# A change to a kernel

A Trainium2 kernel in raw Bass. Each change is traced through the code before it is run; then its result is given, and at the end why.

## The inputs

From the reference program:

~~~python
kernel_name = 'mk_decoder_postln_d1_seqx_r8_9555d8'
~~~

The reference program's inputs, by name, type and shape:

~~~text
x: float32 [4, 256, 256]
ctx_2048: float32 [4, 64, 256]
mask_BxS2_bk0: bool [4, 64]
L0_attn_Wq: float32 [256, 256]
L0_attn_Wk: float32 [256, 256]
L0_attn_Wv: float32 [256, 256]
L0_attn_Wo: float32 [256, 256]
L0_attn_gate: float32 [1, 16, 1, 1]
L0_xattn_norm_w: float32 [256]
L0_xattn_wq: float32 [256, 256]
L0_xattn_wk: float32 [256, 256]
L0_xattn_wv: float32 [256, 256]
L0_xattn_wo: float32 [256, 256]
L0_xattn_wg: float32 [256, 256]
L0_ffn_gate_w: float32 [64, 256]
L0_ffn_wg: float32 [64, 256, 96]
L0_ffn_wu: float32 [64, 256, 96]
L0_ffn_wd: float32 [64, 96, 256]
~~~

## The kernel

This version passes the check below. Parts that the changes do not touch are left out, as marked.

~~~python
from contextlib import ExitStack
import concourse.bass as bass
from concourse import mybir
import numpy as np
ALU = mybir.AluOpType
ACT = mybir.ActivationFunctionType
F32 = mybir.dt.float32
BF16 = mybir.dt.bfloat16
I32 = mybir.dt.int32
U8 = mybir.dt.uint8
AX = mybir.AxisListType
B, T, D = 4, 256, 256
P = 128
NT, NC = T // P, D // P
NH, HD = 16, 16
HC = NH // NC
HV = HD + 1
VW = 32
HG = P // VW
MEM = 64
E, TOPK, INNER, CAP = 64, 8, 96, 64
PAIRS = E // 2
RING = 8
LATE = 11
LATE_GRP = 4
GU_W, WD_W = 2 * 2 * NC * INNER, 2 * D
ROW = D + E
NTOK = B * T
TILES = NTOK // P
ROWS = NTOK + CAP
GRING = 6
YRING = 6
LAG = 5
CHAINS = 3
NEG = -1.0e30
GROUPS_Q = ((0, 3), (0, 2), (0, 1))
GROUPS_K = ((0, 1), (0, 1), (0, 1), (1, 2), (1, 2), (2, 3))
SPLIT_ROWS = 6 * HD
GRP = 8
W_NAMES = ("q", "k", "v", "o", "xq", "xg", "xo", "xk", "xv")
CONST = {}
# ... lines 42 to 46 left out
CONST_W = _at
PARAM_W = NH + NC
def build(nc, x_tok, x_feat, weights, router, params, ctx_feat, mask_row, mask_col, consts,
          wgu, wd, out):
    with ExitStack() as ctx:
        def sb(name, shape, dt=F32):
            return ctx.enter_context(nc.sbuf_tensor(name, shape, dt))
        def ps(name, shape, dt=F32):
            return ctx.enter_context(nc.psum_tensor(name, shape, dt))
        early = sb("early", [P, LATE * (GU_W + WD_W)])
        taken = [0]
        def carve(shape, dt=F32):
            n = int(np.prod(shape)) * (1 if dt == F32 else 2) // (1 if dt == F32 else 4)
            v = early[:, taken[0]:taken[0] + n]
            taken[0] += n
            assert taken[0] <= LATE * (GU_W + WD_W)
            names = " ".join("abcdef"[:len(shape)])
            v = v if dt == F32 else v.bitcast(dt)
            return v.rearrange(f"p ({names}) -> p {names}", **dict(zip("abcdef", shape)))
# ... lines 66 to 68 left out
        identb = sb("identb", [P, P], BF16)
# ... lines 70 to 84 left out
        memory = sb("memory", [P, NC, HC * HV])
        q_op = carve([NH, T], BF16)
        k_op = carve([NH, T], BF16)
        nmax = sb("nmax", [P, NH, NT])
        nmax_parts = sb("nmax_parts", [P, NT, 2, NH], BF16)
# ... lines 90 to 106 left out
        xn = sb("xn", [P, NT, D])
        xn_f = sb("xn_f", [P, NC, T])
        xq_f = sb("xq_f", [P, NC, T])
        ctx_sb = sb("ctx_sb", [P, NC, B, 2, MEM])
# ... lines 111 to 121 left out
        xp_t = sb("xp_t", [P, NT, NH // 2, P])
        sgate = sb("sgate", [P, NT, D])
        rsum = sb("rsum", [P, NT, NH])
        xatt = sb("xatt", [P, NT, D])
# ... lines 126 to 158 left out
        def place(p):
            if RING <= p < RING + LATE:
                return late_gu[:, p - RING], late_wd[:, p - RING]
            r = p if p < RING else (p - LATE) % RING
            return gu_sb[:, r], wd_sb[:, r]
        def loaded(p):
            if RING <= p < RING + LATE:
                g = (p - RING) // LATE_GRP
                return S["late"][g], 32 * (min((g + 1) * LATE_GRP, LATE) - g * LATE_GRP)
            n = p if p < RING else p - LATE
            return S["gu"][n % RING], 32 * (n // RING + 1)
        ACCS = 2 * CHAINS
        fin = early[:, 0:TILES * ACCS * D].rearrange("p (t f d) -> p t f d", t=TILES, f=ACCS)
        fin_base = [32 * len(range(t, PAIRS - LATE, RING)) for t in range(TILES)]
        SA = ps("SA", [P, 1024])
        SB = ps("SB", [P, 1024])
        O = ps("O", [P, 2, 512])
        M = ps("M", [P, 2, 512])
        slot = (SA, SB)
        part_d = nc.dram_tensor("part_d", [B, 2, 3, P, NC, T], BF16, kind="Internal").ap()
        row_d = nc.dram_tensor("row_d", [ROWS, ROW], F32, kind="Internal").ap()
        acc_d = [nc.dram_tensor(f"acc_d{c}", [2 * ROWS, D], F32, kind="Internal").ap() for c in range(CHAINS)]
        PER = dict(
            xf_in=16, xt_in=16, qk_mm=1, v_mm=1, rot=2, rope=2, v_ev=1, high=1, rest_r=1, mid=1, low=1, parts_out=16,
            op_in=16 * (len(GROUPS_Q) + len(GROUPS_K)), fmin=1, fexp=1, feat=1, kfeat_mm=1, kfeat_ev=1,
            mem_mm=1, memory=1, lin_mm=1, s1_mm=GRP, s1_max=GRP, nmax_hi=1, nmax_lo=1, nmax_mm=1, nmax_rows=4,
            s2_mm=GRP, s2_exp=GRP, av_mm=GRP, att_ev=2, att_mm=1, r_lin=2, r_att=2, mix=2, mixed=1, mixed_mm=1, mixed_ev=1, o_mm=1,
            res1=1, stats=4, mv=4, var=2, rstd=2, x1=2, sq=2, ssum=1, rinv=1, xn=2, xn_mm=1, xn_ev=2,
            xq_mm=1, xq_ev=1, gate_mm=1, gate_th=1, kblk=2, x_mm=2, xmax=2, xsub=2, xexp=2,
            xpt_mm=2, xpt_ev=2, xav_mm=2, rsum=2, xatt=1, xatt_mm=1, xatt_ev=1, xo_mm=1, ygate=1, res2=1,
            x2=2, x2_mm=1, x2_ev=1, lg_mm=1, lmax=1, eprob=2, top=2, tsum=1,
            trec=1, left=2, wraw=1, wrow=2, keys=2, keycol=1, keys_mm=1, keys_ev=1, first=CAP // 8, drop=CAP // 8,
            kept=1, row_out=32,
        )
        S = {n: ctx.enter_context(nc.semaphore(n)) for n in PER}
        for n in ("consts", "wqk_in", "wv_in", "w_in", "par_in", "ctx_in", "gates", "setup", "zeroed", "first_key", "vzero",
                  "zero_out", "maskf", "mbias", "xk_mm", "xk_ev", "xv_mm", "xv_ev", "xv_blk", "k_rows",
                  "slots", "tok_mm", "gt_mm", "xin", "gu_mm", "htanh",
                  "hgate", "hid", "hid_mm", "hid_ev", "wd_mm", "yw", "fadd", "fpool", "fstat", "fmv", "fvar",
                  "frstd", "fout", "stored", "passed"):
            S[n] = ctx.enter_context(nc.semaphore(n))
        S["gu"] = [ctx.enter_context(nc.semaphore(f"gu_in{r}")) for r in range(RING)]
        S["gath"] = [ctx.enter_context(nc.semaphore(f"gathered{r}")) for r in range(GRING)]
        S["late"] = [ctx.enter_context(nc.semaphore(f"late_in{r}")) for r in range(-(-LATE // LATE_GRP))]
        S["scat"] = [ctx.enter_context(nc.semaphore(f"scatter{c}")) for c in range(CHAINS)]
        SEEDED = dict(
            sync=("parts_out", "row_out"), gpsimd=("low",), scalar=("mixed_ev", "eprob"),
            vector=("x2", "xn", "feat", "nmax_lo", "drop", "kept", "ygate", "mix", "mixed", "res1", "keys_ev"),
            tensor=("x_mm", "s1_mm", "s2_mm", "av_mm", "lin_mm", "xn_mm", "gate_mm"))
        BASE = {n: 1 for names in SEEDED.values() for n in names}
        def seed(eng, names):
            for n in names:
                eng.sem_inc(S[n], 1)
        def need(eng, name, b, k=None):
            eng.wait_ge(S[name], b * PER[name] + (PER[name] if k is None else k) + BASE.get(name, 0))
            if eng is nc.sync:
                passed(eng, "passed")
        def prev(eng, name, b):
            eng.wait_ge(S[name], b * PER[name] + BASE[name])
            if eng is nc.sync:
                passed(eng, "passed")
        def passed(eng, which="passed"):
            eng.sem_inc(S[which], 1)
        def pipelined(eng, iteration):
            iteration(None, None, 0)
            iteration(0, None, 1)
            with eng.Fori(1, B - 1) as a:
                iteration(a, a - 1, a + 1)
            iteration(B - 1, B - 2, None)
            iteration(None, B - 1, None)
        def load_pair(eng, p):
            gu_p, wd_p = place(p)
            sem, _ = loaded(p)
            eng.dma_start(gu_p, wgu[p]).then_inc(sem, 16)
            eng.dma_start(wd_p, wd[p]).then_inc(sem, 16)
        block = ctx.enter_context(nc.Block())
        @block.sync
        def _(sp):
# ... lines 237 to 246 left out
            def iteration(a, b, c):
# ... lines 248 to 250 left out
                if c is not None:
# ... lines 252 to 257 left out
                    prev(sp, "s2_mm", c)
                    for op, w, groups in ((q_op, 0, GROUPS_Q), (k_op, 1, GROUPS_K)):
                        at = 0
                        for lo, hi in groups:
# ... lines 262 to 268 left out
                    if a is None:
                        sp.wait_ge(S["zeroed"], 1)
                        sp.dma_start(row_d[NTOK:ROWS, :], zeros[0:CAP, 0:ROW]).then_inc(S["zero_out"], 16)
                        for n in range(CHAINS):
                            sp.dma_start(acc_d[n].rearrange("(p r) d -> p r d", p=P),
                                         zeros[:, 0:D].unsqueeze(1).broadcast_to([P, 2 * ROWS // P, D])
                                         ).then_inc(S["zero_out"], 16)
                if a is not None and b is None:
# ... lines 277 to 320 left out
            def norm_scale(b, ln):
                need(pool, "mv", b, NT * ln)
                if ln == 2:
                    need(pool, "x1", b)
                else:
                    prev(pool, "x2", b)
                passed(pool)
                nc.gpsimd.tensor_scalar(rstd[:], mv[:, :, 1], 1e-5, None, ALU.add).then_inc(S["var"], 1)
                need(pool, "var", b, ln)
                nc.gpsimd.tensor_tensor(rstd[:], rstd[:], mhalf[:, 0:NT], ALU.pow).then_inc(S["rstd"], 1)
# ... lines 331 to 358 left out
            def gather(p):
                if p >= GRING:
                    pool.wait_ge(S["hid"], 2 * (p - GRING + 1))
                nc.gpsimd.indirect_dma_start(gath[:, p % GRING, :], None, row_d,
                                             bass.IndirectOffsetOnAxis(ap=idx_in[:, p:p + 1], axis=0)).then_inc(S["gath"][p % GRING], 16)
            def scatter(p):
                pool.wait_ge(S["yw"], p + 1)
                if p >= CHAINS:
                    pool.wait_ge(S["scat"][p % CHAINS], 16 * (p // CHAINS))
                nc.gpsimd.indirect_dma_start(acc_d[p % CHAINS], bass.IndirectOffsetOnAxis(ap=idx_out[:, p:p + 1], axis=0),
                                             yw[:, p % YRING, :], None, bounds_check=2 * ROWS - 1, oob_is_err=True,
                                             compute_op=ALU.add).then_inc(S["scat"][p % CHAINS], 16)
# ... lines 371 to 375 left out
            def final_half(t):
                pool.wait_ge(S["gu"][t], fin_base[t] + 16 * CHAINS)
                by_two = fin[:, t].rearrange("p (c h) d -> p c h d", h=2)
                nc.gpsimd.tensor_tensor(by_two[:, 1:, 0], by_two[:, 1:, 0], by_two[:, 1:, 1], ALU.add).then_inc(S["fpool"], 1)
# ... lines 380 to 389 left out
        def _(act):
# ... lines 391 to 395 left out
            act.wait_ge(S["par_in"], 16)
            nc.scalar.activation(gate_tmp[:], par[:, 0:NH], ACT.Exp, scale=-1.0).then_inc(S["gates"], 1)
            def setup():
                act.wait_ge(S["xk_mm"], 1)
                nc.scalar.activation(xk_f[:].rearrange("p c b m -> p (c b m)"), M[:, 0, :], ACT.Copy).then_inc(S["xk_ev"], 1)
                nc.scalar.activation(k_op[SPLIT_ROWS:P],
                                     con[SPLIT_ROWS:P, CONST["place_of_row"]].unsqueeze(2).broadcast_to([32, NH, T]),
                                     ACT.Copy).then_inc(S["k_rows"], 1)
                nc.scalar.activation(identb[:], ident, ACT.Copy).then_inc(S["k_rows"], 1)
            def iteration(a, b, c):
                def exp_group(g):
                    need(act, "s2_mm", a, g + 1)
                    if g >= 2:
                        need(act, "av_mm", a, g - 1)
                    nc.scalar.activation(probs[:, g % 2].rearrange("p a k t -> p (a k t)"), slot[g % 2][:], ACT.Exp,
                                         scale=HD ** -0.5).then_inc(S["s2_exp"], 1)
                def features_exp():
                    need(act, "fmin", c)
                    nc.scalar.activation(rot_a[:], rot_a[:], ACT.Exp).then_inc(S["fexp"], 1)
                def high_part():
                    need(act, "rope", c)
                    prev(act, "parts_out", c)
                    nc.scalar.activation(parts[:, :, 0], qk[:], ACT.Copy).then_inc(S["high"], 1)
                def middle_part():
                    need(act, "rest_r", c)
                    nc.scalar.activation(parts[:, :, 1], rest[:], ACT.Copy).then_inc(S["mid"], 1)
                def context_turned(t):
                    need(act, "xpt_mm", b, t + 1)
                    nc.scalar.activation(xp_t[:, t].rearrange("p j q -> p (j q)"), M[:].rearrange("p a c -> p (a c)"),
                                         ACT.Copy).then_inc(S["xpt_ev"], 1)
                def context_out():
                    need(act, "xatt_mm", b)
                    nc.scalar.activation(xatt_f[:].rearrange("p c t -> p (c t)"), M[:, 0, :], ACT.Copy).then_inc(S["xatt_ev"], 1)
                def router_rows():
                    need(act, "x2_mm", b)
                    nc.scalar.activation(x2_f[:].rearrange("p c t -> p (c t)"), M[:, 0, :], ACT.Copy).then_inc(S["x2_ev"], 1)
                def router_exp():
                    need(act, "lmax", b)
                    for t in range(NT):
                        nc.scalar.activation(eprob[:, t], M[:, 1, t * E:(t + 1) * E], ACT.Exp,
                                             bias=lmax[:, t:t + 1]).then_inc(S["eprob"], 1)
                if b is not None:
                    for t in range(NT):
                        need(act, "x1", b, t + 1)
                        nc.scalar.activation(sq[:, t], x1[:, t], ACT.Square, accum_out=ssum[:, t:t + 1]).then_inc(S["sq"], 1)
                    need(act, "xn_mm", b)
                    for n in range(NC):
                        nc.scalar.activation(xn_f[:, n], M[:, 0, n * T:(n + 1) * T], ACT.Copy,
                                             scale=par[:, NH + n:NH + n + 1]).then_inc(S["xn_ev"], 1)
                    need(act, "xq_mm", b)
                    nc.scalar.activation(xq_f[:].rearrange("p c t -> p (c t)"), M[:, 1, :], ACT.Copy).then_inc(S["xq_ev"], 1)
                    need(act, "gate_mm", b)
                    prev(act, "ygate", b)
                    nc.scalar.activation(sgate[:].rearrange("p t d -> p (t d)"), M[:, 0, :], ACT.Tanh, scale=0.5
                                         ).then_inc(S["gate_th"], 1)
                    for t in range(NT):
                        need(act, "xsub", b, t + 1)
                        nc.scalar.activation(xp[:, t], xp[:, t], ACT.Exp, scale=HD ** -0.5).then_inc(S["xexp"], 1)
                    context_turned(0)
                if a is not None:
                    need(act, "nmax_mm", a)
                    for i in range(4):
                        nc.scalar.activation(q_op[SPLIT_ROWS:P, 4 * i:4 * i + 4],
                                             SA[0:32, 0:512].bitcast(BF16)[:, 0:T].unsqueeze(1).broadcast_to([32, 4, T]),
                                             ACT.Copy).then_inc(S["nmax_rows"], 1)
                    exp_group(0)
                if b is not None:
                    context_turned(1)
                if a is not None:
                    exp_group(1)
                if c is not None:
                    high_part()
                if a is not None:
                    exp_group(2)
                if c is not None:
                    features_exp()
                if a is not None:
                    exp_group(3)
                if c is not None:
                    middle_part()
                if a is not None:
                    exp_group(4)
                if b is not None:
                    context_out()
                if a is not None:
                    exp_group(5)
                    exp_group(6)
                    exp_group(7)
                    for i in range(2):
                        need(act, "av_mm", a)
                        nc.scalar.activation(att_f[:, 2 * i:2 * i + 2].rearrange("p g t -> p (g t)"), O[:, i, :],
                                             ACT.Copy).then_inc(S["att_ev"], 1)
                if b is not None:
                    router_rows()
                if c is not None:
                    need(act, "v_mm", c)
# ... lines 492 to 499 left out
                if a is not None:
                    need(act, "mixed_mm", a)
                    nc.scalar.activation(mixed_f[:].rearrange("p c t -> p (c t)"), SB[:, 0:512], ACT.Copy).then_inc(S["mixed_ev"], 1)
                if b is not None:
                    router_exp()
            pipelined(act, iteration)
            for i in range(PAIRS + 3):
                if 1 <= i <= PAIRS:
                    p = i - 1
                    act.wait_ge(S["gu_mm"], p + 1)
                    if p >= 2:
                        act.wait_ge(S["hgate"], p - 1)
                    nc.scalar.activation(htanh[:, p % 2, :], M[:, p % 2, 0:INNER], ACT.Tanh, scale=0.5).then_inc(S["htanh"], 1)
                if 2 <= i <= PAIRS + 1:
                    p = i - 2
# ... lines 515 to 518 left out
                if i >= 3:
                    p = i - 3
                    act.wait_ge(S["wd_mm"], p + 1)
                    if p >= YRING:
                        act.wait_ge(S["scat"][(p - YRING) % CHAINS], 16 * ((p - YRING) // CHAINS + 1))
                    nc.scalar.activation(yw[:, p % YRING, :], slot[p % 2][:, 0:D], ACT.Copy, scale=0.5).then_inc(S["yw"], 1)
        @block.vector
        def _(dve):
# ... lines 527 to 529 left out
            def setup():
# ... lines 531 to 537 left out
                nc.vector.tensor_copy(maskf[:], maskc[:]).then_inc(S["maskf"], 1)
                nc.vector.tensor_scalar(mbias[:], maskr[:].unsqueeze(2).broadcast_to([1, B, HC, MEM]), -1.0, -NEG,
                                        ALU.add, ALU.mult).then_inc(S["mbias"], 1)
                dve.wait_ge(S["maskf"], 1)
                nc.vector.tensor_copy(xv_m[:, :, :, HD:HV], maskf[:].unsqueeze(2).unsqueeze(3).broadcast_to([P, B, NH, 1])
                                      ).then_inc(S["xv_ev"], 1)
                for b in range(B):
                    if b % 2 == 0:
                        dve.wait_ge(S["xv_mm"], b // 2 + 1)
                    nc.vector.tensor_scalar(xv_m[:, b, :, 0:HD],
                                            SB[:, b * D:(b + 1) * D].rearrange("p (h d) -> p h d", h=NH),
                                            maskf[:, b:b + 1], None, ALU.mult).then_inc(S["xv_ev"], 1)
                dve.wait_ge(S["xv_ev"], 1 + B)
# ... lines 551 to 555 left out
            def statistics(b, ln):
                need(dve, f"res{ln}", b)
                for t in range(NT):
                    nc.vector.bn_stats(stats[:, t], res[:, t]).then_inc(S["stats"], 1)
                need(dve, "stats", b, NT * ln)
                passed(dve, "passed")
                for t in range(NT):
                    nc.vector.bn_aggr(mv[:, t], stats[:, t]).then_inc(S["mv"], 1)
            def normalized(b, ln, dst, x_sem):
                need(dve, "mv", b, NT * ln)
                need(dve, "rstd", b, ln)
                for t in range(NT):
                    nc.vector.tensor_scalar(dst[:, t, 0:D], res[:, t], mv[:, t, 0:1], rstd[:, t:t + 1],
                                            ALU.subtract, ALU.mult).then_inc(S[x_sem], 1)
            def scores_less_max(b, t):
                need(dve, "x_mm", b, t + 1)
                sc = M[:].rearrange("p a c -> p (a c)").rearrange("p (h m) -> p h m", m=MEM)
                nc.vector.tensor_reduce(xmax[:, t], sc, AX.X, ALU.max).then_inc(S["xmax"], 1)
                need(dve, "xmax", b, t + 1)
                nc.vector.tensor_tensor(xp[:, t], sc, xmax[:, t].unsqueeze(2).broadcast_to([P, NH, MEM]),
                                        ALU.subtract).then_inc(S["xsub"], 1)
# ... lines 577 to 590 left out
            def iteration(a, b, c):
                def score_max(g):
                    need(dve, "s1_mm", a, g + 1)
                    nc.vector.tensor_reduce(nmax[:, 2 * g:2 * g + 2, :].rearrange("p h t -> p (h t)"),
                                            slot[g % 2][:].rearrange("p (n k) -> p n k", k=T), AX.X, ALU.max,
                                            negate=True).then_inc(S["s1_max"], 1)
                def rotate():
                    need(dve, "qk_mm", c)
                    prev(dve, "feat", c)
                    src = O[:].rearrange("p a (c t) -> p (a c) t", c=NC)
                    nc.vector.tensor_tensor(rot_a[:].rearrange("p a c t -> p (a c) t"), src,
                                            cos.unsqueeze(1).broadcast_to([P, 2 * NC, T]), ALU.mult).then_inc(S["rot"], 1)
                    nc.vector.tensor_tensor(rot_b[:].rearrange("p a c t -> p (a c) t"), src,
                                            sin.unsqueeze(1).broadcast_to([P, 2 * NC, T]), ALU.mult).then_inc(S["rot"], 1)
                    need(dve, "rot", c)
                    prev(dve, "low", c)
                    nc.vector.tensor_tensor(qk[:, :, 0], rot_a[:, :, 0], rot_b[:, :, 1], ALU.subtract).then_inc(S["rope"], 1)
                    nc.vector.tensor_tensor(qk[:, :, 1], rot_a[:, :, 1], rot_b[:, :, 0], ALU.add).then_inc(S["rope"], 1)
                    need(dve, "rope", c)
                    nc.vector.tensor_scalar(rot_a[:], qk[:], 0.0, None, ALU.min).then_inc(S["fmin"], 1)
                def features():
                    need(dve, "fexp", c)
                    prev(dve, "lin_mm", c)
                    nc.vector.scalar_tensor_tensor(feat[:].rearrange("p a c t -> p (a c t)"),
                                                   qk[:].rearrange("p a c t -> p (a c t)"), 0.0,
                                                   rot_a[:].rearrange("p a c t -> p (a c t)"), ALU.max, ALU.add
                                                   ).then_inc(S["feat"], 1)
                def memory_heads():
                    need(dve, "mem_mm", c)
                    nc.vector.tensor_tensor(
                        memory[:].rearrange("p c (h v) -> p c h v", v=HV),
                        O[:, 0, 0:NC * HC * HV].rearrange("p (c h v) -> p c h v", c=NC, h=HC),
                        con[:, CONST["head_of_row"]].unsqueeze(1).unsqueeze(3).broadcast_to([P, NC, HC, HV]), ALU.mult
                    ).then_inc(S["memory"], 1)
                def memory_out():
                    need(dve, "lin_mm", c)
                    lin = O[:, :, 0:NH * HV].rearrange("p t (h v) -> p t h v", v=HV)
                    nc.vector.reciprocal(r_lin[:], lin[:, :, :, HD]).then_inc(S["r_lin"], 1)
                    need(dve, "r_lin", c, 1)
                    nc.vector.tensor_tensor(r_lin[:], r_lin[:], gate_mem[:].unsqueeze(1).broadcast_to([P, NT, NH]),
                                            ALU.mult).then_inc(S["r_lin"], 1)
                    need(dve, "r_lin", c)
                    nc.vector.tensor_tensor(mix_a[:], lin[:, :, :, 0:HD], r_lin[:].unsqueeze(3).broadcast_to([P, NT, NH, HD]),
                                            ALU.mult).then_inc(S["mix"], 1)
                def context_out():
                    need(dve, "xav_mm", b)
                    xo = M[:, :, 0:NH * HV].rearrange("p t (h v) -> p t h v", v=HV)
                    nc.vector.tensor_scalar(rsum[:], xo[:, :, :, HD], 1e-30, None, ALU.max).then_inc(S["rsum"], 1)
                    need(dve, "rsum", b, 1)
                    nc.vector.reciprocal(rsum[:], rsum[:]).then_inc(S["rsum"], 1)
                    need(dve, "rsum", b)
                    nc.vector.tensor_tensor(xatt[:].rearrange("p t (h d) -> p t h d", h=NH), xo[:, :, :, 0:HD],
                                            rsum[:].unsqueeze(3).broadcast_to([P, NT, NH, HD]), ALU.mult).then_inc(S["xatt"], 1)
                def second_norm():
                    need(dve, "xo_mm", b)
                    nc.vector.scalar_tensor_tensor(ygate[:].rearrange("p t d -> p (t d)"), sgate[:].rearrange("p t d -> p (t d)"),
                                                   1.0, M[:, 1, :], ALU.add, ALU.mult).then_inc(S["ygate"], 1)
                    need(dve, "ygate", b)
                    nc.vector.scalar_tensor_tensor(res[:].rearrange("p t d -> p (t d)"), ygate[:].rearrange("p t d -> p (t d)"),
                                                   0.5, x1[:].rearrange("p t d -> p (t d)"), ALU.mult, ALU.add
                                                   ).then_inc(S["res2"], 1)
                    prev(dve, "row_out", b)
                    statistics(b, 2)
                    normalized(b, 2, row, "x2")
                def router_max():
                    need(dve, "lg_mm", b)
                    nc.vector.tensor_reduce(lmax[:], M[:, 1, 0:NT * E].rearrange("p (t e) -> p t e", e=E), AX.X, ALU.max,
                                            negate=True).then_inc(S["lmax"], 1)
# ... lines 659 to 684 left out
                def candidates():
                    need(dve, "keys_mm", b)
                    need(dve, "drop", b)
                    nc.vector.tensor_copy(cand[:, CAP:], M[0:E, 1, 256:512]).then_inc(S["keys_ev"], 1)
                def mix():
                    need(dve, "att_mm", a)
                    att = SA[:].rearrange("p (t h v) -> p t h v", t=NT, v=VW)
                    nc.vector.reciprocal(r_att[:], att[:, :, :, HD]).then_inc(S["r_att"], 1)
                    need(dve, "r_att", a, 1)
                    nc.vector.tensor_tensor(r_att[:], r_att[:], gate_att[:].unsqueeze(1).broadcast_to([P, NT, NH]),
                                            ALU.mult).then_inc(S["r_att"], 1)
                    need(dve, "r_att", a)
                    nc.vector.tensor_tensor(mix_b[:], att[:, :, :, 0:HD], r_att[:].unsqueeze(3).broadcast_to([P, NT, NH, HD]),
                                            ALU.mult).then_inc(S["mix"], 1)
                    need(dve, "mix", a)
                    nc.vector.tensor_tensor(mixed[:].rearrange("p t d -> p (t d)"), mix_a[:].rearrange("p t h d -> p (t h d)"),
                                            mix_b[:].rearrange("p t h d -> p (t h d)"), ALU.add).then_inc(S["mixed"], 1)
                if b is not None:
                    need(dve, "o_mm", b)
                    need(dve, "xt_in", b)
                    nc.vector.tensor_tensor(res[:].rearrange("p t d -> p (t d)"), SB[:, 512:1024],
                                            xt[:].rearrange("p t d -> p (t d)"), ALU.add).then_inc(S["res1"], 1)
                    statistics(b, 1)
# ... lines 708 to 719 left out
                    for g in range(2, 5):
                        score_max(g)
                if b is not None:
                    scores_less_max(b, 0)
                if a is not None:
                    score_max(5)
                if b is not None:
                    scores_less_max(b, 1)
                if a is not None:
                    for g in range(6, GRP):
                        score_max(g)
                    need(dve, "s1_max", a)
                    prev(dve, "nmax_lo", a)
                    by_t = nmax[:].rearrange("p h t -> p t h")
                    nc.vector.tensor_copy(nmax_parts[:, :, 0, :], by_t).then_inc(S["nmax_hi"], 1)
                    need(dve, "nmax_hi", a)
                    nc.vector.tensor_tensor(nmax_parts[:, :, 1, :], by_t, nmax_parts[:, :, 0, :], ALU.subtract
                                            ).then_inc(S["nmax_lo"], 1)
                if c is not None:
                    rotate()
                if b is not None:
                    dve.wait_ge(S["setup"], 4)
                    choose(b, range(CAP // 8 if c is not None else 5))
                if c is not None:
                    features()
                if b is not None:
                    context_out()
                    if c is None:
                        choose(b, range(5, CAP // 8))
                    second_norm()
                if c is not None and a is None:
                    setup()
                if a is not None:
                    mix()
                if b is not None:
                    router_max()
                if c is not None:
# ... lines 757 to 771 left out
            for e in range(2):
                r = slice(e * CAP, (e + 1) * CAP)
                src = SB[r, 0:E].rearrange("p (j e) -> p j e", e=2)[:, :, e]
                nc.vector.tensor_copy(idx_in[r], src).then_inc(S["slots"], 1)
                nc.vector.tensor_scalar(idx_out[r], src, float(e * ROWS), None, ALU.add).then_inc(S["slots"], 1)
# ... lines 777 to 809 left out
            for t in range(TILES):
# ... lines 811 to 814 left out
                nc.vector.tensor_scalar(fin[:, t, 0], fin[:, t, 0], mv[:, t % 2, 0:1], rstd[:, t % 2:t % 2 + 1],
                                        ALU.subtract, ALU.mult).then_inc(S["fout"], 1)
        @block.tensor
        def _(pe):
            seed(pe, SEEDED["tensor"])
            def mm(o, l, r, start=True, stop=True):
                return nc.tensor.matmul(o, l, r, start=start, stop=stop)
            def setup():
                pe.wait_ge(S["ctx_in"], 48)
# ... lines 824 to 829 left out
                for b in range(B):
                    for c in range(NC):
                        i = mm(SB[:, b * D:(b + 1) * D], ctx_sb[:, c, b], w_sb["xv"][:, c], c == 0, c == NC - 1)
                    if b % 2:
                        i.then_inc(S["xv_mm"], 1)
            def project(dst, wname, src):
                for o in range(NC):
                    for c in range(NC):
                        i = mm(dst[:, o * T:(o + 1) * T], w_sb[wname][:, c, o * P:(o + 1) * P], src[:, c, :], c == 0, c == NC - 1)
                return i
            def project_tok(dst, wname, src):
                for t in range(NT):
                    for c in range(NC):
                        i = mm(dst[:, t * D:(t + 1) * D], src[:, c, t * P:(t + 1) * P], w_sb[wname][:, c], c == 0, c == NC - 1)
                return i
            def turn(dst, src):
                for t in range(NT):
                    for c in range(NC):
                        i = nc.tensor.transpose(dst[:, c * T + t * P:c * T + (t + 1) * P], src[:, t, c * P:(c + 1) * P], ident)
                return i
            def iteration(a, b, c):
                def first(g):
                    if g == 0:
                        need(pe, "op_in", a)
                        prev(pe, "mix", a)
                        prev(pe, "res1", a)
                        if b is None:
                            pe.wait_ge(S["xv_ev"], 1 + B)
                    if g >= 2:
                        need(pe, "s1_max", a, g - 1)
                    for n in range(2 * NT):
                        j, t = 2 * g + n // NT, n % NT
                        i = mm(slot[g % 2][:, n * T:(n + 1) * T], q_op[0:SPLIT_ROWS, j, t * P:(t + 1) * P],
                               k_op[0:SPLIT_ROWS, j, :])
                    i.then_inc(S["s1_mm"], 1)
                def maxima_turned():
                    need(pe, "nmax_lo", a)
                    if b is None:
                        pe.wait_ge(S["k_rows"], 2)
                    for t in range(NT):
                        i = nc.tensor.transpose(SA[0:32, 0:512].bitcast(BF16)[:, t * P:(t + 1) * P],
                                                nmax_parts[:, t].rearrange("p s h -> p (s h)"), identb[:])
                    i.then_inc(S["nmax_mm"], 1)
                def second(g):
                    if g < 2:
                        need(pe, "s1_max", a)
                    else:
                        need(pe, "s2_exp", a, g - 1)
                    need(pe, "nmax_rows", a)
                    for i in range(2):
                        for k in range(NT):
                            n = i * NT + k
                            m = mm(slot[g % 2][:, n * T:(n + 1) * T], k_op[:, 2 * g + i, k * P:(k + 1) * P], q_op[:, 2 * g + i, :])
                    m.then_inc(S["s2_mm"], 1)
                def weighted(g):
                    if g == 0:
                        need(pe, "mix", a, 1)
                        if c is not None:
                            need(pe, "rot", c)
                    need(pe, "s2_exp", a, g + 1)
                    for i in range(2):
                        h = head_of(2 * g + i)
                        r, q = h % HG, h // HG
                        for k in range(NT):
                            m = mm(O[r * VW:(r + 1) * VW, q // 2, (q % 2) * T:(q % 2 + 1) * T], vaug[:, k, h, :],
                                   probs[:, g % 2, i, k, :], k == 0, k == NT - 1)
                    m.then_inc(S["av_mm"], 1)
                def queries_keys():
                    need(pe, "xf_in", c)
                    if a is not None:
                        need(pe, "mix", a, 1)
                    project(O[:, 0, :], "q", xf)
                    project(O[:, 1, :], "k", xf).then_inc(S["qk_mm"], 1)
                def values():
                    if a is not None:
                        need(pe, "att_ev", a)
                    else:
                        need(pe, "rot", c)
                        pe.wait_ge(S["wv_in"], 16)
                    project_tok(O[:, 0, :], "v", xf).then_inc(S["v_mm"], 1)
                def key_features():
                    need(pe, "feat", c)
                    if a is None:
                        pe.wait_ge(S["consts"], 16)
                    for t in range(NT):
                        for n in range(NC):
                            i = nc.tensor.transpose(O[:, 1, t * D + n * P:t * D + (n + 1) * P], feat[:, 1, n, t * P:(t + 1) * P], ident)
                    i.then_inc(S["kfeat_mm"], 1)
                def memory_products():
                    need(pe, "v_ev", c)
                    need(pe, "kfeat_ev", c)
                    for n in range(NC):
                        for t in range(NT):
                            i = mm(O[:, 0, n * HC * HV:(n + 1) * HC * HV], kfeat_tok[:, t, n * P:(n + 1) * P],
                                   vaug[:, t, n * HC:(n + 1) * HC, 0:HV], t == 0, t == NT - 1)
                    i.then_inc(S["mem_mm"], 1)
                def memory_read():
                    need(pe, "memory", c)
                    for t in range(NT):
                        for n in range(NC):
                            i = mm(O[:, t, n * HC * HV:(n + 1) * HC * HV], feat[:, 0, n, t * P:(t + 1) * P], memory[:, n])
                    i.then_inc(S["lin_mm"], 1)
                def context_scores(t):
                    need(pe, "kblk", b)
                    if t == 0:
                        need(pe, "xq_ev", b)
                        need(pe, "gate_th", b)
                    else:
                        need(pe, "xsub", b, t)
                    for n in range(NC):
                        mm(M[:, n, :], xq_f[:, n, t * P:(t + 1) * P], xk_blk[:, n], True, False)
                        i = mm(M[:, n, :], ones_row[:], mbias[:, bass.ds(b, 1)].rearrange("o b h m -> o (b h m)"), False, True)
                    i.then_inc(S["x_mm"], 1)
                def context_turned(t):
                    need(pe, "xexp", b, t + 1)
                    if t == 0:
                        need(pe, "xsub", b)
                    else:
                        need(pe, "xpt_ev", b, t)
                    for j in range(NH // 2):
                        i = nc.tensor.transpose(M[:, j // 4, (j % 4) * P:(j % 4 + 1) * P],
                                                xp[:, t, 2 * j:2 * j + 2, :].rearrange("p h m -> p (h m)"), ident)
                    i.then_inc(S["xpt_mm"], 1)
                def context_weighted(t):
                    need(pe, "xpt_ev", b)
                    for j in range(NH // 2):
                        i = mm(M[:, t, 2 * j * HV:(2 * j + 2) * HV], xp_t[:, t, j, :],
                               xv_blk[:, bass.ds(b, 1), j].rearrange("p b e v -> p (b e v)"))
                    i.then_inc(S["xav_mm"], 1)
                def context_out(step):
                    if step == 0:
                        need(pe, "xatt", b)
                        turn(M[:, 0, :], xatt).then_inc(S["xatt_mm"], 1)
                    else:
                        need(pe, "xatt_ev", b)
                        project_tok(M[:, 1, :], "xo", xatt_f).then_inc(S["xo_mm"], 1)
                def router_rows():
                    need(pe, "x2", b)
                    turn(M[:, 0, :], row).then_inc(S["x2_mm"], 1)
                def router_scores():
                    need(pe, "x2_ev", b)
                    for t in range(NT):
                        for n in range(NC):
                            i = mm(M[:, 1, t * E:(t + 1) * E], x2_f[:, n, t * P:(t + 1) * P], router_sb[:, n], n == 0, n == NC - 1)
                    i.then_inc(S["lg_mm"], 1)
                def router_keys():
                    need(pe, "keys", b)
                    passed(pe)
                    for t in range(NT):
                        i = nc.tensor.transpose(M[0:E, 1, 256 + t * P:256 + (t + 1) * P], keys[:, t], ident)
                    i.then_inc(S["keys_mm"], 1)
                if a is not None:
                    first(0)
                    first(1)
                    first(2)
                if b is not None:
                    pe.wait_ge(S["setup"], 4)
                    pe.wait_ge(S["xk_ev"], 1)
                    pe.wait_ge(S["mbias"], 1)
                    pe.wait_ge(S["xv_blk"], 2)
                    need(pe, "xn", b)
                    prev(pe, "eprob", b)
                    prev(pe, "keys_ev", b)
                    turn(M[:, 0, :], xn).then_inc(S["xn_mm"], 1)
                if a is not None:
                    first(3)
                if b is not None:
                    need(pe, "xn_ev", b)
                    project(M[:, 1, :], "xq", xn_f).then_inc(S["xq_mm"], 1)
                    project_tok(M[:, 0, :], "xg", xn_f).then_inc(S["gate_mm"], 1)
                if a is not None:
                    first(4)
                if b is not None:
                    context_scores(0)
                if a is not None:
                    first(5)
                if b is not None:
                    context_scores(1)
                if c is not None:
                    queries_keys()
                if a is not None:
                    first(6)
                    first(7)
                if b is not None:
                    context_turned(0)
                if a is not None:
                    maxima_turned()
                if b is not None:
                    context_turned(1)
                if a is not None:
                    second(0)
                    second(1)
                    weighted(0)
                if b is not None:
                    context_weighted(0)
                if a is not None:
                    second(2)
                    weighted(1)
                if b is not None:
                    context_weighted(1)
                if a is not None:
                    second(3)
                    weighted(2)
                    second(4)
                    weighted(3)
                if b is not None:
                    context_out(0)
                if a is not None:
                    second(5)
                    weighted(4)
                if b is not None:
                    context_out(1)
                if a is not None:
                    second(6)
                    weighted(5)
                    second(7)
                    weighted(6)
                    weighted(7)
                if b is not None:
                    router_rows()
                if a is not None:
                    for t in range(NT):
                        for n in range(NH // HG):
                            need(pe, "att_ev", a, n // 2 + 1)
                            i = nc.tensor.transpose(SA[:, t * 512 + n * P:t * 512 + (n + 1) * P], att_f[:, n, t * P:(t + 1) * P], ident)
                    i.then_inc(S["att_mm"], 1)
                if c is not None:
                    values()
                    key_features()
                if b is not None:
                    router_scores()
                if a is not None:
                    need(pe, "mixed", a)
                    turn(SB[:, 0:512], mixed).then_inc(S["mixed_mm"], 1)
                if c is not None:
                    memory_products()
                if a is not None:
                    need(pe, "mixed_ev", a)
                    project_tok(SB[:, 512:1024], "o", mixed_f).then_inc(S["o_mm"], 1)
                if c is not None and a is None:
                    setup()
                if c is not None:
                    memory_read()
                if b is not None:
                    router_keys()
            pe.wait_ge(S["wqk_in"], 32)
            pipelined(pe, iteration)
            pe.wait_ge(S["slots"], 4)
            nc.tensor.transpose(SB[:, 0:E], tokd[:].rearrange("e a c -> e (a c)"), ident[0:E, 0:E]).then_inc(S["tok_mm"], 1)
            pe.wait_ge(S["slots"], 8)
            for i in range(PAIRS + 3):
                if i < PAIRS:
# ... lines 1082 to 1084 left out
                    for c in range(NC):
                        m = nc.tensor.transpose(O[:, i % 2, c * P:(c + 1) * P], gath[:, i % GRING, c * P:(c + 1) * P], ident)
                    m.then_inc(S["gt_mm"], 1)
                if 1 <= i <= PAIRS:
# ... lines 1089 to 1099 left out
                if 2 <= i <= PAIRS + 1:
                    p = i - 2
                    pe.wait_ge(S["hid"], 2 * (p + 1))
                    if p >= 2:
                        pe.wait_ge(S["hid_ev"], p - 1)
                    nc.tensor.transpose(slot[p % 2][0:INNER, 512:512 + P], hid[:, p % 2, :], ident).then_inc(S["hid_mm"], 1)
                if i >= 3:
                    p = i - 3
# ... lines 1108 to 1114 left out
def head_of(j):
    return (j % NC) * HC + j // NC
_IN = ["x_tok", "x_feat", "weights", "router", "params", "ctx_feat", "mask_row", "mask_col", "consts",
       "wgu", "wd"]
def lay_out(i):
# ... lines 1120 to 1125 left out
    ws = {"q": np.asarray(i["L0_attn_Wq"])[perm].T, "k": np.asarray(i["L0_attn_Wk"])[perm].T,
          "v": np.asarray(i["L0_attn_Wv"]).T, "o": np.asarray(i["L0_attn_Wo"]).T,
          "xq": np.asarray(i["L0_xattn_wq"]).T, "xk": np.asarray(i["L0_xattn_wk"]).T, "xv": np.asarray(i["L0_xattn_wv"]).T,
          "xo": np.asarray(i["L0_xattn_wo"]).T, "xg": np.asarray(i["L0_xattn_wg"]).T}
    a["weights"] = np.stack([ws[n].reshape(NC, P, D).transpose(1, 0, 2) for n in W_NAMES])
    a["router"] = np.asarray(i["L0_ffn_gate_w"]).T.reshape(NC, P, E).transpose(1, 0, 2)
    gate = np.broadcast_to(np.asarray(i["L0_attn_gate"]).reshape(1, NH), (P, NH))
    a["params"] = np.concatenate([gate, np.asarray(i["L0_xattn_norm_w"]).reshape(NC, P).T], 1)
    c = np.asarray(i["ctx_2048"]).transpose(2, 0, 1).reshape(NC, P, B, 1, MEM).transpose(1, 0, 2, 3, 4)
    a["ctx_feat"] = np.broadcast_to(c, (P, NC, B, 2, MEM))
    m = np.asarray(i["mask_BxS2_bk0"])
    a["mask_row"] = m[None]
# ... lines 1138 to 1155 left out
def kernel(**inputs):
    import concourse.bacc as bacc
    from concourse.bass_utils import run_bass_kernel_spmd
    nc = bacc.Bacc("TRN2", target_bir_lowering=False, num_devices=1)
    arrays = lay_out(inputs)
    args = [nc.dram_tensor(n, a.shape, mybir.dt.from_np(a.dtype), kind="ExternalInput").ap() for n, a in arrays.items()]
    out = nc.dram_tensor("out", (NTOK // P, P, D), F32, kind="ExternalOutput").ap()
    build(nc, *args, out)
    r = run_bass_kernel_spmd(nc, [arrays], core_ids=[0])
    return r.results[0]["out"].reshape(B, T, D)
~~~

## The check

Each version is built for the chip and then run in the instruction-level simulator with its race detector on. The run must end, and the outputs must be finite and agree with the reference within bounds. A version can fail by a data race, a semaphore race, a deadlock, NaN or inf, wrong values, a read of memory that it has not written, or a refusal by the build. The simulator fills memory that was never written with NaN and refuses most reads of bytes that still belong to an earlier tile.

## Change 1, to the kernel above

~~~diff
--- before.py
+++ after.py
@@ -181,7 +181,7 @@
         PER = dict(
             xf_in=16, xt_in=16, qk_mm=1, v_mm=1, rot=2, rope=2, v_ev=1, high=1, rest_r=1, mid=1, low=1, parts_out=16,
             op_in=16 * (len(GROUPS_Q) + len(GROUPS_K)), fmin=1, fexp=1, feat=1, kfeat_mm=1, kfeat_ev=1,
-            mem_mm=1, memory=1, lin_mm=1, s1_mm=GRP, s1_max=GRP, nmax_hi=1, nmax_lo=1, nmax_mm=1, nmax_rows=4,
+            mem_mm=1, memory=1, lin_mm=1, s1_mm=GRP, s1_max=GRP, nmax_hi=1, nmax_lo=1, nmax_mm=1, nmax_rows=2, nmax_rows2=2,
             s2_mm=GRP, s2_exp=GRP, av_mm=GRP, att_ev=2, att_mm=1, r_lin=2, r_att=2, mix=2, mixed=1, mixed_mm=1, mixed_ev=1, o_mm=1,
             res1=1, stats=4, mv=4, var=2, rstd=2, x1=2, sq=2, ssum=1, rinv=1, xn=2, xn_mm=1, xn_ev=2,
             xq_mm=1, xq_ev=1, gate_mm=1, gate_th=1, kblk=2, x_mm=2, xmax=2, xsub=2, xexp=2,
@@ -446,7 +446,7 @@
                     nc.scalar.activation(xq_f[:].rearrange("p c t -> p (c t)"), M[:, 1, :], ACT.Copy).then_inc(S["xq_ev"], 1)
                     need(act, "gate_mm", b)
                     prev(act, "ygate", b)
-                    nc.scalar.activation(sgate[:].rearrange("p t d -> p (t d)"), M[:, 0, :], ACT.Tanh, scale=0.5
+                    nc.scalar.activation(sgate[:].rearrange("p t d -> p (t d)"), O[:, 0, :], ACT.Tanh, scale=0.5
                                          ).then_inc(S["gate_th"], 1)
                     for t in range(NT):
                         need(act, "xsub", b, t + 1)
@@ -454,14 +454,14 @@
                     context_turned(0)
                 if a is not None:
                     need(act, "nmax_mm", a)
-                    for i in range(4):
+                    for i in range(2):
                         nc.scalar.activation(q_op[SPLIT_ROWS:P, 4 * i:4 * i + 4],
-                                             SA[0:32, 0:512].bitcast(BF16)[:, 0:T].unsqueeze(1).broadcast_to([32, 4, T]),
+                                             SB[0:32, 0:512].bitcast(BF16)[:, 0:T].unsqueeze(1).broadcast_to([32, 4, T]),
                                              ACT.Copy).then_inc(S["nmax_rows"], 1)
+                if b is not None:
+                    context_turned(1)
+                if a is not None:
                     exp_group(0)
-                if b is not None:
-                    context_turned(1)
-                if a is not None:
                     exp_group(1)
                 if c is not None:
                     high_part()
@@ -735,6 +735,11 @@
                     need(dve, "nmax_hi", a)
                     nc.vector.tensor_tensor(nmax_parts[:, :, 1, :], by_t, nmax_parts[:, :, 0, :], ALU.subtract
                                             ).then_inc(S["nmax_lo"], 1)
+                    need(dve, "nmax_mm", a)
+                    for i in range(2, 4):
+                        nc.vector.tensor_copy(q_op[SPLIT_ROWS:P, 4 * i:4 * i + 4],
+                                              SB[0:32, 512:1024].bitcast(BF16)[:, 0:T].unsqueeze(1).broadcast_to([32, 4, T])
+                                              ).then_inc(S["nmax_rows2"], 1)
                 if c is not None:
                     rotate()
                 if b is not None:
@@ -866,16 +871,23 @@
                     need(pe, "nmax_lo", a)
                     if b is None:
                         pe.wait_ge(S["k_rows"], 2)
-                    for t in range(NT):
-                        i = nc.tensor.transpose(SA[0:32, 0:512].bitcast(BF16)[:, t * P:(t + 1) * P],
-                                                nmax_parts[:, t].rearrange("p s h -> p (s h)"), identb[:])
+                    for n in range(2):
+                        for t in range(NT):
+                            i = nc.tensor.transpose(SB[0:32, n * 512:(n + 1) * 512].bitcast(BF16)[:, t * P:(t + 1) * P],
+                                                    nmax_parts[:, t].rearrange("p s h -> p (s h)"), identb[:])
                     i.then_inc(S["nmax_mm"], 1)
                 def second(g):
                     if g < 2:
                         need(pe, "s1_max", a)
                     else:
                         need(pe, "s2_exp", a, g - 1)
-                    need(pe, "nmax_rows", a)
+                    if g == 1:
+                        need(pe, "nmax_rows", a)
+                        need(pe, "nmax_rows2", a)
+                    elif g < 4:
+                        need(pe, "nmax_rows", a, g // 2 + 1)
+                    else:
+                        need(pe, "nmax_rows2", a, g // 2 - 1)
                     for i in range(2):
                         for k in range(NT):
                             n = i * NT + k
@@ -894,11 +906,14 @@
                             m = mm(O[r * VW:(r + 1) * VW, q // 2, (q % 2) * T:(q % 2 + 1) * T], vaug[:, k, h, :],
                                    probs[:, g % 2, i, k, :], k == 0, k == NT - 1)
                     m.then_inc(S["av_mm"], 1)
-                def queries_keys():
+                def queries():
                     need(pe, "xf_in", c)
                     if a is not None:
                         need(pe, "mix", a, 1)
+                    if b is not None:
+                        need(pe, "gate_th", b)
                     project(O[:, 0, :], "q", xf)
+                def keys_of_self():
                     project(O[:, 1, :], "k", xf).then_inc(S["qk_mm"], 1)
                 def values():
                     if a is not None:
@@ -933,7 +948,6 @@
                     need(pe, "kblk", b)
                     if t == 0:
                         need(pe, "xq_ev", b)
-                        need(pe, "gate_th", b)
                     else:
                         need(pe, "xsub", b, t)
                     for n in range(NC):
@@ -996,22 +1010,26 @@
                 if b is not None:
                     need(pe, "xn_ev", b)
                     project(M[:, 1, :], "xq", xn_f).then_inc(S["xq_mm"], 1)
-                    project_tok(M[:, 0, :], "xg", xn_f).then_inc(S["gate_mm"], 1)
                 if a is not None:
                     first(4)
                 if b is not None:
                     context_scores(0)
+                    if a is not None:
+                        need(pe, "mix", a, 1)
+                    project_tok(O[:, 0, :], "xg", xn_f).then_inc(S["gate_mm"], 1)
                 if a is not None:
                     first(5)
                 if b is not None:
                     context_scores(1)
-                if c is not None:
-                    queries_keys()
                 if a is not None:
                     first(6)
                     first(7)
+                if c is not None:
+                    queries()
                 if b is not None:
                     context_turned(0)
+                if c is not None:
+                    keys_of_self()
                 if a is not None:
                     maxima_turned()
                 if b is not None:
@@ -1019,14 +1037,15 @@
                 if a is not None:
                     second(0)
                     second(1)
+                if b is not None:
+                    context_weighted(0)
+                if a is not None:
                     weighted(0)
-                if b is not None:
-                    context_weighted(0)
-                if a is not None:
                     second(2)
+                if b is not None:
+                    context_weighted(1)
+                if a is not None:
                     weighted(1)
-                if b is not None:
-                    context_weighted(1)
                 if a is not None:
                     second(3)
                     weighted(2)
@@ -1036,23 +1055,23 @@
                     context_out(0)
                 if a is not None:
                     second(5)
+                if b is not None:
+                    context_out(1)
+                if a is not None:
                     weighted(4)
-                if b is not None:
-                    context_out(1)
-                if a is not None:
                     second(6)
                     weighted(5)
                     second(7)
                     weighted(6)
                     weighted(7)
-                if b is not None:
-                    router_rows()
                 if a is not None:
                     for t in range(NT):
                         for n in range(NH // HG):
                             need(pe, "att_ev", a, n // 2 + 1)
                             i = nc.tensor.transpose(SA[:, t * 512 + n * P:t * 512 + (n + 1) * P], att_f[:, n, t * P:(t + 1) * P], ident)
                     i.then_inc(S["att_mm"], 1)
+                if b is not None:
+                    router_rows()
                 if c is not None:
                     values()
                     key_features()
~~~

### Trace

1. Hunks in order.
 - `PER`: `nmax_rows` 4→2, new semaphore `nmax_rows2=2`.
 - ACT `gate_th`: source M bank 0 → O bank 0.
 - ACT: two row copies (heads 0..7) from SB bank 0; `context_turned(1)` moves ahead of `exp_group(0)`.
 - DVE: waits `nmax_mm`, then two copies into q_op heads 8..15 from SB bank 1.
 - PE `maxima_turned`: transposes go twice, into SB banks 0 and 1, instead of SA bank 0.
 - PE `second`: split waits.
 - PE `queries_keys` → `queries` (O bank 0, waits `gate_th`) and `keys_of_self` (O bank 1).
 - PE `context_scores(0)` loses its `gate_th` wait.
 - PE order: gate product after `context_scores(0)`, into O bank 0; queries after `first(7)`; keys after `context_turned(0)`; `context_weighted` and `context_out(1)` earlier; `router_rows` after the att_f transposes.

2. Names and counts. `S` is built from `PER`, so `nmax_rows2` exists; about 152 semaphores stand against the 256 on the core, of which some are reserved. Neither row semaphore is in `SEEDED`, so base is 0. For a=0, a full wait is 2; for a=2, it is 2·2+2=6. Each engine adds two per trip. Counts agree.

3. Does each `second(g)` wait for its own q_op rows? It reads heads 2g and 2g+1. g=0: heads 0,1, `nmax_rows` 1 (heads 0..3). g=1: both semaphores in full. g=2 and 3: `g // 2 + 1`=2, heads 4..7. g=4 and 5: `nmax_rows2` 1, heads 8..11. g=6 and 7: 2, heads 12..15. Every head is covered.

4. Is SB free when the maxima land there? The last readers are `score_max(1,3,5,7)`. DVE runs `need(dve, "s1_max", a)` before `nmax_hi`, and PE waits `nmax_lo`. On the far side `second(1)` is the first new writer of SB, and it waits for all ACT and DVE row copies. `second(0)` writes SA, whose eight maxima are covered by `need(pe, "s1_max", a)`. ACT reads bank 0 and DVE bank 1, so these two do not share a bank.

5. Operand legality of the new DVE copy: bf16 read from PSUM, 32 partitions starting at 0, output q_op partitions 96..127 in bf16 SBUF, shape [32,4,256]. The page on PSUM in the Trainium skill lets VectorE read any dtype there at element alignment, and the single PSUM input satisfies its limit of one. The PE transposes keep bf16 in and out, with even unit-step 128-column runs, so pairs fill aligned words. Each lies within one 2 KiB bank.

6. WAR on q_op rows 96..127: could DVE overwrite them while trip a-1 still multiplies? `nmax_mm` of a follows `second(7)` of a-1 on PE, whose matmuls complete in program order. Closed by `need(dve, "nmax_mm", a)`. The DMA side fills rows 0..95 only: (3+2+1)·16=96.

7. O bank 0 before the gate product. The previous tenant is `memory_out` of the earlier trip, which reads both banks. `need(pe, "mix", a, 1)` stands before the product when a exists; trip a=1 waits for 2+1+1=4: seed, memory mix 0, full mix 0, memory mix 1. In the last trip a is None; the earlier tenants are weighted products read by `att_ev`, and PE waited for both halves before the previous att_f transposes. No reader remains.

8. O bank 0 after the gate. With c present, `queries` waits `gate_th` before overwriting. With a=3, b=2, c=None there are no queries: can `weighted(0)` overwrite O while Tanh still reads it? PE has passed `need(pe, "xexp", b, t + 1)` and `s2_exp` 1 by then, incremented by ACT instructions behind Tanh. The skill's PSUM page gives ScalarE's queue as strict FIFO and says an engine-attached increment fires on completion. The code also waits for partial counts from one engine (`att_ev` 1 of 2), so ordered completion carries this. The order is indirect but present.

9. The removed wait also served DVE's read of `sgate` in `second_norm`, which waits only `xo_mm`. With c present the chain is gate_th → queries → xo_mm. For c=None it is Tanh → (ACT FIFO) xexp → context_turned → … → xo_mm. The same argument as step 8 carries it. The last trip also has `xexp` before `xo_mm`, so the first expert transpose into O lies behind it as well.

10. M bank 0 for `context_scores(0)` without `gate_th`: the gate no longer lives there. Bank 0 was last read by `xn_ev`, waited for before xq; bank 1 by `xq_ev`, still waited for. `context_weighted(0)` earlier still needs both `xpt_ev`, so ACT's reading of M is over. `context_out(1)` earlier keeps `xatt_ev`, and bank 1's reader on DVE finished with `xatt`.

11. Cycle search, middle trip (1,0,2). PE: `first(4)`, scores 0, gate; the gate needs `mix` from the previous trip. ACT: `xq_ev`, `gate_th`, `xexp`; `xsub` 1 needs `x_mm` 1, already issued. `first(5)` needs `s1_max` 4, `first(7)` needs 6, and DVE reaches `score_max(5)` after `scores_less_max(0)`. Queries need `gate_th`, with nothing later behind it. Turn 0 needs `xexp` 1; then keys; then maxima need `nmax_lo`. DVE then waits `nmax_mm`, just issued, and goes on to `rotate`, whose `qk_mm` came before. No cycle so far.

12. ACT after that: two rows, then `context_turned(1)` waits `xpt_mm` 2. PE gives that before `second(0)`, needing only `xpt_ev` 1, already past. `second(1)` needs `nmax_rows2`, which DVE supplies before `rotate`. `context_weighted(0)` needs `xpt_ev` 2, which ACT now gives ahead of `exp_group(0)`; the old order would also have got there. `weighted(0)` needs `rot`, available.

13. Later part: `context_out(1)` before `weighted(4)` needs `xatt_ev`. ACT reaches it after `exp_group(4)`, which needs `s2_mm` 5 and `av_mm` 3; `second(4)` and `weighted(2)` are behind PE. `second(5)` needs `s2_exp` 4, also behind. `router_rows` after the att_f transposes: ACT does `att_ev` before its own `router_rows`, and DVE's `x2` precedes `mix`, so neither waits on the other.

14. First trip (None,None,0): queries and keys run without mix or gate waits on fresh O. Trip (0,None,1): gate skipped, `k_rows` waited for before identb is used. Left-out lines (parts of choose, setup, iteration and the pool queue) may hold a `gate_mm` user; its meaning, xn_f consumed, still holds after the move.

15. Values: the same transposed bf16 maxima go to the same heads, copied exactly; Tanh reads the same product layout. Nothing printed alters the arithmetic. The riskiest access is `weighted(0)` over O bank 0 with c=None, together with DVE's `sgate` read; `need(pe, "xexp", b, t + 1)` on ACT's in-order queue closes both. The forecast is a pass, with residual doubt about that implied order under the detector.

Verdict before the run: it passes the check (chance of passing: 79 in 100).

### Result

The version passed the check.

## Why change 1 passed

A near version failed with a data race:

~~~text
PsumBankConflict: PSUM bank conflict (core 0): Activation READ(SB) and the earlier DVE READ(SB) both use PSUM bank 2, partitions 0-31, and nothing orders them: the earlier instruction is DVE instruction #35 and engine Activation is only synchronized with DVE instructions through #33.
Prior Instruction I-1448 : DVE TensorCopy out=[dt.bfloat16@early_set+2724864:[[28160, 32], [1, 1024]]] in=[dt.bfloat16@SB_set:[[2048, 32], [0, 4], [1, 256]]]  update:S[nmax_rows2]++1
[cut]
~~~

From that version to this one:

~~~diff
--- before.py
+++ after.py
@@ -739,5 +739,5 @@
                     for i in range(2, 4):
                         nc.vector.tensor_copy(q_op[SPLIT_ROWS:P, 4 * i:4 * i + 4],
-                                              SB[0:32, 0:512].bitcast(BF16)[:, 0:T].unsqueeze(1).broadcast_to([32, 4, T])
+                                              SB[0:32, 512:1024].bitcast(BF16)[:, 0:T].unsqueeze(1).broadcast_to([32, 4, T])
                                               ).then_inc(S["nmax_rows2"], 1)
                 if c is not None:
@@ -872,7 +872,8 @@
                     if b is None:
                         pe.wait_ge(S["k_rows"], 2)
-                    for t in range(NT):
-                        i = nc.tensor.transpose(SB[0:32, 0:512].bitcast(BF16)[:, t * P:(t + 1) * P],
-                                                nmax_parts[:, t].rearrange("p s h -> p (s h)"), identb[:])
+                    for n in range(2):
+                        for t in range(NT):
+                            i = nc.tensor.transpose(SB[0:32, n * 512:(n + 1) * 512].bitcast(BF16)[:, t * P:(t + 1) * P],
+                                                    nmax_parts[:, t].rearrange("p s h -> p (s h)"), identb[:])
                     i.then_inc(S["nmax_mm"], 1)
                 def second(g):
~~~

The easiest place to break was the doubled row copy. After `need(act, "nmax_mm", a)` and `need(dve, "nmax_mm", a)`, ScalarE and VectorE both read the transposed maxima from partitions 0-31 of `SB`, and nothing orders the two engines against each other.

The rule comes from the Trainium skill's PSUM page and agrees with the message: two engines on one bank and 32-partition quadrant must be ordered, reads against reads included.

What keeps it right is that PE writes the maxima twice, `SB[0:32, n * 512:(n + 1) * 512]`, and VectorE reads `SB[0:32, 512:1024]` while ScalarE reads `SB[0:32, 0:512]`. 512 fp32 are 2 KiB, so the two readers use different banks.

The near version had one copy and VectorE read `SB[0:32, 0:512]`. Its run reports `Activation READ(SB) and the earlier DVE READ(SB)` on bank 2, partitions 0-31. The prior instruction is I-1448, the TensorCopy that updates `nmax_rows2`; the Activation side is likely the `nmax_rows` copy, its line being cut.

The original kernel had a single reader of these rows, ScalarE in `SA`. `second(1)`, the next writer of `SB`, waits for both row semaphores.

The trace in hindsight. The forecast was right. Step 4 decided it: "ACT reads bank 0 and DVE bank 1, so these two do not share a bank" is the separation that the near version lacked.

Step 12 is false where it says the second turn is "needing only `xpt_ev` 1": `context_turned(1)` on PE also runs `need(pe, "xexp", b, t + 1)`, a count of 2 for the trip. Both `xexp` increments precede ScalarE's `context_turned(0)`, so no cycle follows.

Step 4's "eight maxima" of `SA` is a miscount: the eight `s1_max` increments cover both slots, and only the four even groups read `SA`; the wait for all eight still covers them. The other counts hold on recounting: 152 semaphores, 96 rows, the `mix` wait of 4. Step 14's remark on another `gate_mm` user rested on left-out lines. The pass settles, for the simulator, the doubt about the implied order of Tanh before `weighted(0)` and the `sgate` read; on a chip it is not run.

To carry over. When a PSUM read is split between ScalarE and VectorE to run in parallel, check that the two sources lie in different banks or quadrants, because two unordered reads of one bank and quadrant also conflict.
